# A change to a kernel

A Trainium2 kernel in raw Bass. Each change is traced through the code before it is run; then its result is given, and at the end why.

## The inputs

From the reference program:

~~~python
kernel_name = 'mk_audio_tower_d1_tok_audfeat512_r4_4b8731'
~~~

The reference program's inputs, by name, type and shape:

~~~text
x: float32 [32, 375, 128]
L0_tok_W: float32 [128, 128]
L0_tok_b: float32 [128]
L0_attn_Wu: float32 [384, 128]
L0_attn_bu: float32 [384]
L0_attn_Wv: float32 [384, 128]
L0_attn_bv: float32 [384]
L0_attn_Wo: float32 [128, 384]
L0_attn_bo: float32 [128]
L0_attn_Wp: float32 [128, 1]
L0_attn_bp: float32 [128]
L0_attn_Wl: float32 [3, 128, 128]
L0_attn_bl: float32 [3, 128]
L0_attn_Wr: float32 [384, 128]
L0_attn_br: float32 [384]
L0_ffn_Wg: float32 [128, 8]
L0_ffn_bg: float32 [8]
L0_ffn_W1: float32 [8, 128, 512]
L0_ffn_b1: float32 [8, 512]
L0_ffn_W2: float32 [8, 512, 128]
L0_ffn_b2: float32 [8, 128]
~~~

## The kernel

This version passes the check below. Parts that the changes do not touch are left out, as marked.

~~~python
from contextlib import ExitStack
import concourse.bass as bass
from concourse import mybir
F32 = mybir.dt.float32
F32R = mybir.dt.float32r
I32 = mybir.dt.int32
U32 = mybir.dt.uint32
ALU = mybir.AluOpType
ACT = mybir.ActivationFunctionType
P = 128
B, L, D = 32, 375, 128
K = 128
LO = L - K + 1
HALF = LO // 2
NB = 2
TOK = NB * LO
T = B // NB
PAIRS = T // 2
CH = 384
MC = CH // P
NE, FF = 8, 512
# ... lines 22 to 24 left out
SKEW = LO + HALF
LAGS = 512
Q = 64
# ... lines 28 to 37 stand in the diff
    o_dram = nc.dram_tensor("o_dram", [CH, B, LO], F32).ap()
    comb_dram = nc.dram_tensor("comb_dram", [2, NE * GROUPS, HALF], F32).ap()
    with ExitStack() as ctx:
        def sem(name):
            return ctx.enter_context(nc.semaphore(name))
        def in_sbuf(stack):
# ... lines 44 to 50 stand in the diff
        mean_mat = sb("mean_mat", [P, P])
        ident = sb("ident", [P, P])
        row_mean = sb("row_mean", [1, P])
# ... lines 54 to 61 stand in the diff
        idx_f = lb("idx_f", [P, LAGS])
        r_h = lb("r_h", [P, LAGS])
        r_sq = lb("r_sq", [P, LAGS])
        r_ms = lb("r_ms", [P, LAGS])
# ... lines 66 to 76 left out
        ee = [lb(f"ee{s}", [P, NB, LO - 1]) for s in range(2)]
        lag_stack.close()
        w1_hi = sb("w1_hi", [P, NE, FF], F32R)
# ... lines 80 to 86 stand in the diff
        xt = [fb(f"xt{s}", [P, NB, L]) for s in range(2)]
        tn = [fb(f"tn{s}", [P, 3, NB]) for s in range(2)]
        sc = [fb(f"sc{s}", [P, NB, L]) for s in range(2)]
        ht = [fb(f"ht{s}", [P, TOK]) for s in range(2)]
        sq1 = [fb(f"sq1{s}", [P, TOK]) for s in range(2)]
        lnv1 = [fb(f"lnv1{s}", [P, TOK]) for s in range(2)]
        y01 = [fb(f"y01{s}", [P, TOK]) for s in range(2)]
# ... lines 94 to 115 stand in the diff
        y02 = sb("y02", [P, TOK])
        ys2 = sb("ys2", [P, TOK])
# ... lines 118 to 127 left out
        es = sb("es", [HALF, GROUPS])
        pr = sb("pr", [HALF, 2, GROUPS])
        oh = sb("oh", [HALF, 2, GROUPS, NE])
# ... lines 131 to 144 stand in the diff
        z_done, tau_done, coef_steps = sem("z_done"), sem("tau_done"), sem("coef_steps")
        fold_mm, fold_hi, fold_lo = sem("fold_mm"), sem("fold_hi"), sem("fold_lo")
        lag_h, lag_sq, lag_ms, lag_rms = sem("lag_h"), sem("lag_sq"), sem("lag_ms"), sem("lag_rms")
        lag_copied, lag_staged, lag_r = sem("lag_copied"), sem("lag_staged"), sem("lag_r")
        lag_add, lag_inv, lag_g, lag_mm = sem("lag_add"), sem("lag_inv"), sem("lag_g"), sem("lag_mm")
        lag_out, lag_stored = sem("lag_out"), sem("lag_stored")
        x_in = [sem(f"x_in{s}") for s in range(2)]
        conv_steps, conv_done = sem("conv_steps"), sem("conv_done")
        h_done, xc_done, sq_done, var_done = sem("h_done"), sem("xc_done"), sem("sq_done"), sem("var_done")
        ln_done, y0_done, ys_done = sem("ln_done"), sem("y0_done"), sem("ys_done")
        nt_done, w_done, xn_done = sem("nt_done"), sem("w_done"), sem("xn_done")
        hi_done, lo_done = sem("hi_done"), sem("lo_done")
        stored1 = [sem(f"stored1{s}") for s in range(2)]
        uv_mm, uv_act = sem("uv_mm"), sem("uv_act")
        u_stored = [sem(f"u_stored{s}") for s in range(2)]
# ... lines 160 to 165 stand in the diff
        w2_hi_done, w2_lo_done = sem("w2_hi_done"), sem("w2_lo_done")
        uoh_in = [sem(f"uoh_in{s}") for s in range(2)]
        y_done, att_done, h2_done = sem("y_done"), sem("att_done"), sem("h2_done")
        xc2, sq2_done, var2, ln2, y0s, yss = (sem(n) for n in ("xc2", "sq2_done", "var2", "ln2", "y0s", "yss"))
        nt2_done, w2s, xn2_done, hi2, lo2 = (sem(n) for n in ("nt2_done", "w2s", "xn2_done", "hi2", "lo2"))
        gate_mm, gate_steps, gap_exp, comb_done, combT, cT_done = (
            sem(n) for n in ("gate_mm", "gate_steps", "gap_exp", "comb_done", "combT", "cT_done"))
        comb_stored = [sem(f"comb_stored{s}") for s in range(2)]
        cb_in = [sem(f"cb_in{s}") for s in range(2)]
        up_mm, hid_h, hid_l, down_mm = sem("up_mm"), sem("hid_h"), sem("hid_l"), sem("down_mm")
        scaled_done, added = sem("scaled_done"), sem("added")
        out_stored = [sem(f"out_stored{s}") for s in range(2)]
        H_CR, XN_CR, XC_CR, UV_CR, UM_CR, EV_CR, W_CR, DMA_CR = 4, 2, 2, 4, 14, 4, 1, 16
        def m(a, n):
            return mat_sb[:, a:a + n]
# ... lines 181 to 184 left out
        def _(sp):
            for s in range(2):
                sp.sem_inc(stored1[s], DMA_CR)
                sp.sem_inc(u_stored[s], DMA_CR)
# ... lines 189 to 194 stand in the diff
            for s in range(2):
                sp.dma_start(xt[s][:], x[:, NB * s:NB * s + NB, :]).then_inc(x_in[s], 16)
            def store_h(g):
                for s in range(2):
                    t = 2 * g + s
                    sp.wait_ge(h_done, H_CR + 2 * t + 2)
                    sp.dma_start(h_dram[bass.ds(t, 1)].rearrange("a p n -> (a p) n"), ht[s][:]).then_inc(stored1[s], 16)
            with sp.Fori(0, PAIRS - 1) as g:
                for s in range(2):
                    t = 2 * g + s
                    sp.wait_ge(conv_done, 2 * t + 2)
                    sp.dma_start(xt[s][:], x[:, bass.ds(NB * (t + 2), NB), :]).then_inc(x_in[s], 16)
                store_h(g)
            store_h(PAIRS - 1)
            sp.wait_ge(lag_out, MC)
# ... lines 210 to 235 stand in the diff
                    sp.dma_start(o_groups[bass.ds(3 * i + q, 1)].rearrange("a p q l -> (a p) q l"), ot[q][:]
                                 ).then_inc(o_stored[q], 16)
# ... lines 238 to 256 stand in the diff
                sp.wait_ge(cT_done, t + 1)
                sp.dma_start(comb_dram[s], cT[:]).then_inc(comb_stored[s], 16)
# ... lines 259 to 269 stand in the diff
                    t = 2 * i + s
                    if load:
# ... lines 272 to 283 left out
            for s in range(2):
                sp.wait_ge(out_stored[s], 16 * PAIRS)
        @block.gpsimd
        def _(pool):
            pool.sem_inc(h_done, H_CR)
            pool.memset(mean_mat[:], 1.0 / D).then_inc(consts, 1)
            pool.memset(row_mean[:], 1.0 / D).then_inc(consts, 1)
# ... lines 291 to 313 left out
            def pair(g, par, ahead=True):
                for s in range(2):
                    t = 2 * g + s
                    pool.wait_ge(y0_done, t + 1)
                    pool.tensor_tensor(sq1[s][:], y01[s][:], y01[s][:], ALU.mult).then_inc(ys_done, 1)
                if ahead:
                    scale_h(g + 1)
                for s in range(2):
                    t = 2 * g + s
                    pool.wait_ge(xn_done, XN_CR + t + 1)
                    if not isinstance(g, int) or g > 0:
                        pool.wait_ge(uv_mm, 14 * g)
# ... lines 326 to 336 left out
            pool.wait_ge(uv_act, UV_CR + 7 * T)
            for s in range(2):
                pool.wait_ge(u_stored[s], DMA_CR + 16 * PAIRS)
                pool.wait_ge(stored1[s], DMA_CR + 16 * PAIRS)
            def stage_v(i, first):
# ... lines 342 to 354 stand in the diff
                    if e == 0:
                        if not first:
                            pool.wait_ge(out_stored[s], 16 * i)
                        src = h2[s]
                    else:
                        pool.wait_ge(added, NE * t + e)
                        src = acc[s]
                    pool.tensor_tensor(acc[s][:], src[:], scaled[e % 2][:], ALU.add).then_inc(added, 1)
# ... lines 363 to 374 left out
        def _(pe):
# ... lines 376 to 379 left out
            pe.sem_inc(xc_done, XC_CR)
            pe.sem_inc(uv_mm, UM_CR)
            XC1, VAR1, UV = bank[0:2], bank[2:4], bank[4:8]
            NET = VAR1[1]
# ... lines 384 to 388 left out
            HU = UVG // 2
# ... lines 390 to 420 left out
            def project(g, par, ahead=True, net=None, last=False):
                for k in range(14):
# ... lines 423 to 435 left out
                    if c == 0:
                        pe.wait_ge(hi_done, t + 1)
                        pe.wait_ge(lo_done, t + 1)
                    pe.wait_ge(uv_act, 7 * t + c + 1)
                    ps = UV[(14 * par + k) % 4]
                    if c < MC:
                        split_product(ps[:, 0:TOK], uvg_hi[:, P * c:P * c + P], uvg_lo[:, P * c:P * c + P],
                                      hi, lo, True, True).then_inc(uv_mm, 1)
                    else:
# ... lines 445 to 448 left out
                        pe.matmul(ps[0:HALF, 0:CH], tl, uvg_hi[:, CH:2 * CH], start=False, stop=True
                                  ).then_inc(uv_mm, 1)
            net_ms(0)
            centred(0)
            variance(0, 1)
# ... lines 454 to 460 stand in the diff
            project(PAIRS - 2, 0, ahead=False)
            project(PAIRS - 1, 1, ahead=False, last=True)
            pe.wait_ge(uv_act, UV_CR + 7 * T)
            pe.wait_ge(lag_out, MC)
            def toeplitz(i):
                for r in range(GI):
                    if r == GI // 2:
# ... lines 468 to 474 stand in the diff
                        pe.wait_ge(v_staged, 3 * i + r // 4 + 1)
                    ps = bank[r % 4]
# ... lines 477 to 483 stand in the diff
            with pe.Fori(0, IT) as i:
# ... lines 485 to 497 stand in the diff
                if not (isinstance(t, int) and t < 1):
                    pe.wait_ge(xn2_done, t)
                pe.matmul(XC[:, 0:TOK], centre[:], h2[s][:], start=True, stop=True).then_inc(xc2, 1)
            def prep_var(t):
                pe.wait_ge(sq2_done, t + 1)
                pe.matmul(ATT[:, 0:TOK], mean_mat[:], sq2[:], start=True, stop=True).then_inc(var2, 1)
# ... lines 504 to 510 stand in the diff
                    ps = ATT[0:HALF, NE * q:NE * q + NE]
                    pe.matmul(ps, th, gh, start=True, stop=False)
                    pe.matmul(ps, th, gl, start=False, stop=False)
                    mm = pe.matmul(ps, tl, gh, start=False, stop=True)
                mm.then_inc(gate_mm, 1)
            def prep_turn(t):
                pe.wait_ge(comb_done, t + 1)
                pe.transpose(ATT[0:NE * GROUPS, 64:64 + HALF], comb[:].rearrange("p e g -> p (e g)"),
                             ident[0:HALF, 0:HALF]).then_inc(combT, 1)
            def down(t, k):
# ... lines 521 to 526 left out
                mm = split_product(DOWN[e % 2][:, 0:TOK], w2_hi[:, e, w], w2_lo[:, e, w],
                                   hid_hi[k % NR][:], hid_lo[k % NR][:], f == 0, f == FC - 1)
                mm.then_inc(down_mm, 1)
            def up(t, k, s):
                e, f = k // FC, k % FC
                if not (isinstance(t, int) and t == 0 and k < 4):
                    pe.wait_ge(hid_l, NE * FC * t + k - 3)
                split_product(UP[k % 4][:, 0:TOK], w1_hi[:, e, P * f:P * f + P], w1_lo[:, e, P * f:P * f + P],
# ... lines 535 to 551 stand in the diff
                        down(t, k - LAG)
                    elif not first:
                        down(t - 1, NE * FC + k - LAG)
# ... lines 555 to 563 stand in the diff
                for s in range(2):
                    tile(2 * i + s, s)
            tile(T - 2, 0)
# ... lines 567 to 570 left out
        def _(act):
            act.sem_inc(uv_act, UV_CR)
            act.sem_inc(toep_out, EV_CR)
# ... lines 574 to 576 left out
            UV, NET = bank[4:8], bank[3]
            act.activation(coef[:, 0], UV[2][:, 0:B], ACT.Sigmoid, bias=tok_bias[:], scale=0.1).then_inc(tau_done, 1)
            HU = UVG // 2
            act.wait_ge(iota_done, 3)
            act.activation(r_h[:], idx_f[:], ACT.Identity, bias=col(C_BP), scale=col(C_WP)).then_inc(lag_h, 1)
            act.wait_ge(lag_h, 1)
            act.activation(r_sq[:], r_h[:], ACT.Square).then_inc(lag_sq, 1)
# ... lines 584 to 589 stand in the diff
                act.activation(sq1[s][:], bank[s][:, 0:TOK], ACT.Square).then_inc(sq_done, 1)
            def rstd(g, rms=None):
                act.preload_act_table_set("natural_log_exp_and_others")
                for s in range(2):
# ... lines 594 to 596 left out
                    act.activation(lnv1[s][:], bank[2 + s][:, 0:TOK], ACT.Ln, bias=eps_col[:]).then_inc(ln_done, 1)
# ... lines 598 to 602 left out
            def project(g, par, ahead=True, net=None, last=False):
                for k in range(14):
                    if ahead and k in (9, 10):
                        square(g + 2, k - 9)
                    if net is not None and k == 4:
                        act.wait_ge(lag_mm, net + 1)
                        act.activation(r_h[:], NET[:, 0:LAGS], ACT.Identity, bias=b_layer[:]).then_inc(lag_h, 1)
# ... lines 610 to 619 left out
                    if c == 0:
                        act.wait_ge(u_stored[s], 16 * g + DMA_CR)
                    act.wait_ge(uv_mm, UM_CR + 7 * t + c + 1)
                    if c < MC:
# ... lines 624 to 630 stand in the diff
                        act.dma_start(u_dram[bass.ds(t, 1)].rearrange("a p m n -> (a p) m n"), ut[s][:]
                                      ).then_inc(u_stored[s], 16)
# ... lines 633 to 640 left out
                rstd(2 * j + 2)
                project(2 * j + 1, 1, net=j)
# ... lines 643 to 663 stand in the diff
                act.activation(sq2[:], XC[:, 0:TOK], ACT.Square).then_inc(sq2_done, 1)
            def prep_rstd(t):
                act.wait_ge(var2, t + 1)
                act.activation(lnv2[:], ATT[:, 0:TOK], ACT.Ln, bias=eps_col[:]).then_inc(ln2, 1)
# ... lines 668 to 673 left out
            def prep_hi(t, s):
                act.wait_ge(xn2_done, t + 1)
                if not (isinstance(t, int) and t < 2):
                    act.wait_ge(up_mm, NE * FC * (t - 1))
                act.activation(hl3[s][:, 0], xn2[:], ACT.Copy, bias=1.0).then_inc(hi2, 1)
# ... lines 679 to 694 stand in the diff
                    if not (isinstance(t, int) and t == 0 and k < NR):
                        act.wait_ge(down_mm, j - NR + 1)
                    act.activation(hid_hi[k % NR][:], bank[k % 4][:, 0:TOK], ACT.Relu).then_inc(hid_h, 1)
            act.preload_act_table_set("natural_log_exp_and_others")
# ... lines 699 to 706 stand in the diff
                    tile(2 * i + s, s, True)
            tile(T - 2, 0, True)
            tile(T - 1, 1, False)
        @block.vector
# ... lines 711 to 716 stand in the diff
            dve.wait_ge(iota_done, 2)
            dve.tensor_copy(idx_f[:], idx_i[:]).then_inc(iota_done, 1)
# ... lines 719 to 729 left out
            for j in range(1, 7):
                step(dve.scalar_tensor_tensor(den[:, j], pw[:, j], 1.0, den[:, j - 1], ALU.add, ALU.mult))
                step(dve.tensor_tensor(pw[:, j + 1], pw[:, j], pw[:, j], ALU.mult))
            step(dve.tensor_scalar(coef[:, 1], pw[:, 7], -1.0, None, ALU.mult))
            step(dve.reciprocal(coef[:, 2], den[:, 6]))
            HU = UVG // 2
            for k in range(2):
# ... lines 737 to 742 stand in the diff
            def net_norm(l):
                dve.wait_ge(lag_rms, l + 1)
# ... lines 745 to 748 left out
                dve.scalar_tensor_tensor(r_g[:], r_h[:], 0.0, r_inv[:], ALU.max, ALU.mult).then_inc(lag_g, 1)
            def conv(i):
                for s in range(2):
# ... lines 752 to 754 left out
                    dve.tensor_copy(tn[s][:], coef[:, :, bass.ds(NB * t, NB)]).then_inc(conv_steps, 1)
                    for b in range(NB):
                        if b == 0:
                            dve.wait_ge(conv_steps, 5 * t + 1)
                        dve.scalar_tensor_tensor(ee[s][:, b], xt[s][:, b, 0:LO - 1], tn[s][:, 1, b:b + 1],
                                                 xt[s][:, b, K:L], ALU.mult, ALU.add).then_inc(conv_steps, 1)
                        dve.tensor_tensor_scan(sc[s][:, b, 0:K], tn[s][:, 0, b:b + 1].to_broadcast([P, K]),
                                               xt[s][:, b, 0:K], 0.0, ALU.mult, ALU.add).then_inc(conv_steps, 1)
# ... lines 763 to 767 left out
            def norm1(g, par):
# ... lines 769 to 781 left out
                for s in range(2):
                    t = 2 * g + s
                    dve.wait_ge(hi_done, t + 1)
                    dve.scalar_tensor_tensor(hl1[par][s][:, 1], xn1[s][:], 1.0, hl1[par][s][:, 0].bitcast(F32),
                                             ALU.add, ALU.subtract).then_inc(lo_done, 1)
# ... lines 787 to 790 left out
            with dve.Fori(0, 3) as j:
# ... lines 792 to 795 left out
                norm1(2 * j + 2, 0)
# ... lines 797 to 809 stand in the diff
                        dve.wait_ge(w1_hi_done, i + 1)
                        w = bass.ds(i, 1)
# ... lines 812 to 823 stand in the diff
                dve.wait_ge(uoh_in[s], 80 * (i + 1))
                if not (isinstance(t, int) and t < 2):
# ... lines 826 to 828 left out
            def prep_nt(t):
                dve.wait_ge(yss, t + 1)
                dve.scalar_tensor_tensor(nt2[:], ATT[:, 0:TOK], LN_EPS, ys2[:], ALU.add, ALU.mult).then_inc(nt2_done, 1)
            def prep_w(t):
                dve.wait_ge(nt2_done, t + 1)
                dve.scalar_tensor_tensor(nt2[:], nt2[:], -3.0, y02[:], ALU.add, ALU.mult).then_inc(w2s, 1)
            def prep_xn(t):
                dve.wait_ge(w2s, t + 1)
                if not (isinstance(t, int) and t < 1):
                    dve.wait_ge(lo2, t)
                dve.scalar_tensor_tensor(xn2[:], XC[:, 0:TOK], -0.5, nt2[:], ALU.mult, ALU.mult).then_inc(xn2_done, 1)
            def prep_lo(t, s):
                dve.wait_ge(hi2, t + 1)
                dve.scalar_tensor_tensor(hl3[s][:, 1], xn2[:], 1.0, hl3[s][:, 0].bitcast(F32), ALU.add, ALU.subtract
                                         ).then_inc(lo2, 1)
            G_A = 2
            route_steps, top_steps = sem("route_steps"), sem("top_steps")
            def prep_top(t):
                dve.wait_ge(gate_mm, t + 1)
                dve.tensor_copy(lg[:], ATT[0:HALF, 0:NE * GROUPS].rearrange("p (g e) -> p g e", e=NE)
                                ).then_inc(gate_steps, 1)
                dve.wait_ge(gate_steps, G_A * t + 1)
                dve.memset(turn[:], 0.0)
                for g in range(GROUPS):
                    dve.max(top[:, g], lg[:, g]).then_inc(top_steps, 1)
            def prep_index(t):
                dve.wait_ge(top_steps, 8 * t + GROUPS)
                dve.memset(turn[:], 0.0)
                for g in range(GROUPS):
                    dve.max_index(topi[:, g], top[:, g], lg[:, g]).then_inc(top_steps, 1)
                dve.tensor_tensor(gap[:], top[:, :, 1], top[:, :, 0], ALU.subtract).then_inc(gate_steps, 1)
            def prep_comb(t):
                S = 8
                def bc(v):
                    return v.unsqueeze(2).to_broadcast([HALF, GROUPS, NE])
                dve.wait_ge(top_steps, 8 * t + 8)
                dve.tensor_copy(topf[:], topi[:]).then_inc(route_steps, 1)
                dve.wait_ge(gap_exp, t + 1)
                dve.tensor_scalar(es[:], ed[:], 1.0, None, ALU.add).then_inc(route_steps, 1)
                dve.wait_ge(route_steps, S * t + 2)
                dve.reciprocal(pr[:, 0], es[:]).then_inc(route_steps, 1)
                dve.wait_ge(route_steps, S * t + 3)
                dve.tensor_tensor(pr[:, 1], ed[:], pr[:, 0], ALU.mult).then_inc(route_steps, 1)
                for j in range(2):
                    dve.tensor_tensor(oh[:, j], iota_e[0:HALF], bc(topf[:, :, j]), ALU.is_equal).then_inc(route_steps, 1)
                dve.wait_ge(route_steps, S * t + 6)
                for j in range(2):
                    dve.tensor_tensor(oh[:, j], oh[:, j], bc(pr[:, j]), ALU.mult).then_inc(route_steps, 1)
                dve.wait_ge(route_steps, S * t + 8)
                if not (isinstance(t, int) and t < 1):
                    dve.wait_ge(combT, t)
                dve.tensor_tensor(comb[:].rearrange("p e g -> p g e"), oh[:, 0], oh[:, 1], ALU.add).then_inc(comb_done, 1)
            def prep_turn(t):
                dve.wait_ge(combT, t + 1)
                dve.tensor_copy(cT[:], ATT[0:NE * GROUPS, 64:64 + HALF]).then_inc(cT_done, 1)
            def scale(t, e, s, i):
                dve.wait_ge(down_mm, NE * FC * t + FC * e + FC)
                dve.wait_ge(cb_in[s], 16 * i + 16)
                if not (isinstance(t, int) and t == 0 and e < 2):
                    dve.wait_ge(added, NE * t + e - 1)
# ... lines 889 to 913 stand in the diff
                    dve.wait_ge(hid_h, j + 1)
                    if not (isinstance(t, int) and t == 0 and k < NR):
                        dve.wait_ge(down_mm, j - NR + 1)
                    dve.scalar_tensor_tensor(hid_lo[k % NR][:], bank[k % 4][:, 0:TOK], 0.0,
                                             hid_hi[k % NR][:].bitcast(F32), ALU.max, ALU.subtract
                                             ).then_inc(hid_l, 1)
                    if k % FC == 3:
                        if k > 4:
# ... lines 922 to 942 stand in the diff
                for s in range(2):
                    tile(2 * i + s, s, i)
            tile(T - 2, 0, PAIRS - 1)
            tile(T - 1, 1, PAIRS - 1, prep=False)
            scale(T - 1, NE - 1, 1, PAIRS - 1)
def kernel(**inputs):
# ... lines 949 to 952 left out
    def lay(v):
        return np.ascontiguousarray(v)
    def by_part(v):
        return v.reshape(-1, P).T
    arrays = {
        "x_t": lay(a["x"].transpose(2, 0, 1)),
# ... lines 959 to 966 stand in the diff
        "rows": lay(np.concatenate([a["L0_attn_bu"], a["L0_attn_bv"], a["L0_ffn_bg"]])[None]),
        "b1": lay(a["L0_ffn_b1"]),
        "w1": lay(a["L0_ffn_W1"].transpose(1, 0, 2)),
# ... lines 970 to 977 left out
~~~

## The check

Each version is built for the chip and then run in the instruction-level simulator with its race detector on. The run must end, and the outputs must be finite and agree with the reference within bounds. A version can fail by a data race, a semaphore race, a deadlock, NaN or inf, wrong values, a read of memory that it has not written, or a refusal by the build. The simulator fills memory that was never written with NaN and refuses most reads of bytes that still belong to an earlier tile.

## Change 1, to the kernel above

~~~diff
--- before.py
+++ after.py
@@ -28,10 +28,10 @@
 QG = 4
 GR = CH // QG
 IT, GI = NE, GR // NE
-M_TOK, M_L0, M_R, M_UVG, M_O, M_END = 0, 128, 512, 896, 1672, 2056
+M_TOK, M_L0, M_R, M_UVG, M_END = 0, 128, 512, 896, 1672
 UVG = 2 * CH + NE
 C_TOKB, C_WP, C_BP, C_BL, C_BR, C_BO, C_B2, C_END = 0, 1, 2, 3, 6, 9, 10, 18
-def build(nc, x, feat, mats, cols, rows, b1, w1, w2, out):
+def build(nc, x, feat, mats, wo, cols, rows, b1, w1, w2, out):
     h_dram = nc.dram_tensor("h_dram", [T, P, TOK], F32).ap()
     u_dram = nc.dram_tensor("u_dram", [T, P, MC, TOK], F32).ap()
     lag_dram = nc.dram_tensor("lag_dram", [CH, LAGS], F32).ap()
@@ -44,7 +44,7 @@
             return lambda name, shape, dt=F32: stack.enter_context(nc.sbuf_tensor(name, shape, dt))
         bank = [ctx.enter_context(nc.psum_tensor(f"bank{i}", [P, 512], F32)) for i in range(8)]
         sb = in_sbuf(ctx)
-        mat_sb = sb("mat_sb", [P, M_END])
+        wo_sb = sb("wo_sb", [P, MC, P])
         col_sb = sb("col_sb", [P, C_END])
         row_sb = sb("row_sb", [1, UVG])
         centre = sb("centre", [P, P])
@@ -54,8 +54,8 @@
         eps_col = sb("eps_col", [P, 1])
         one_col = sb("one_col", [P, 1])
         iota_e = sb("iota_e", [P, GROUPS, NE])
-        uvg_hi = sb("uvg_hi", [P, UVG], F32R)
-        uvg_lo = sb("uvg_lo", [P, UVG], F32R)
+        gate_hi = sb("gate_hi", [P, NE], F32R)
+        gate_lo = sb("gate_lo", [P, NE], F32R)
         lag_stack = ExitStack()
         lb = in_sbuf(lag_stack)
         idx_i = lb("idx_i", [P, LAGS], I32)
@@ -80,7 +80,7 @@
         w1_lo = sb("w1_lo", [P, NE, FF], F32R)
         early = ExitStack()
         eb = in_sbuf(early)
-        V = eb("V", [HALF, 2, CH, B])
+        V = eb("V", [HALF, CH, 2, B])
         first = ExitStack()
         fb = in_sbuf(first)
         iota_i = fb("iota_i", [P, GROUPS, NE], I32)
@@ -94,22 +94,27 @@
         xn1 = [fb(f"xn1{s}", [P, TOK]) for s in range(2)]
         hl1 = [[fb(f"hl1{par}{s}", [P, 2, TOK], F32R) for s in range(2)] for par in range(2)]
         ut = [fb(f"ut{s}", [P, MC, TOK]) for s in range(2)]
+        uvg_hi = fb("uvg_hi", [P, UVG], F32R)
+        uvg_lo = fb("uvg_lo", [P, UVG], F32R)
+        mat_sb = fb("mat_sb", [P, M_END])
         first.close()
         third = ExitStack()
         hb = in_sbuf(third)
-        TR = 4
+        TR = 6
         skew = [hb(f"skew{r}", [P, QG, Q + Q + SKEW]) for r in range(TR)]
         ot = [hb(f"ot{q}", [P, 4, LO]) for q in range(3)]
-        vst = [hb(f"vst{q}", [HALF, 2, 16, B]) for q in range(3)]
+        vst = [hb(f"vst{q}", [HALF, 16, 2, B]) for q in range(3)]
         w1_raw = hb("w1_raw", [P, FF])
-        b1_raw = hb("b1_raw", [1, FF])
+        b1_raw = row_sb[:, 0:FF]
         third.close()
         early.close()
         w2_hi = sb("w2_hi", [P, NE, FF], F32R)
         w2_lo = sb("w2_lo", [P, NE, FF], F32R)
-        uu = [sb(f"uu{s}", [P, MC, TOK]) for s in range(2)]
+        w2_raw = [sb(f"w2_raw{k}", [P, FF]) for k in range(2)]
+        uu0, hh0 = sb("uu0", [P, MC, TOK]), sb("hh0", [P, TOK])
+        uu = [uu0, sb("uu1", [P, MC, TOK])]
         oo = [sb(f"oo{s}", [P, MC, TOK]) for s in range(2)]
-        hh = [sb(f"hh{s}", [P, TOK]) for s in range(2)]
+        hh = [hh0, sb("hh1", [P, TOK])]
         h2 = [sb(f"h2{s}", [P, TOK]) for s in range(2)]
         sq2 = sb("sq2", [P, TOK])
         lnv2 = sb("lnv2", [P, TOK])
@@ -131,14 +136,12 @@
         comb = sb("comb", [HALF, NE, GROUPS])
         cT = sb("cT", [NE * GROUPS, HALF])
         cb = [sb(f"cb{s}", [P, NE, TOK]) for s in range(2)]
-        staging = ExitStack()
-        w2_raw = [in_sbuf(staging)(f"w2_raw{k}", [P, FF]) for k in range(2)]
-        staging.close()
         NR = 4
         hid_hi = [sb(f"hid_hi{r}", [P, TOK], F32R) for r in range(NR)]
         hid_lo = [sb(f"hid_lo{r}", [P, TOK], F32R) for r in range(NR)]
         scaled = [sb(f"scaled{r}", [P, TOK]) for r in range(2)]
         acc = [sb(f"acc{s}", [P, TOK]) for s in range(2)]
+        wo_in = sem("wo_in")
         mats_in, cols_in, feat_in = sem("mats_in"), sem("cols_in"), sem("feat_in")
         consts = sem("consts")
         iota_done = sem("iota_done")
@@ -160,6 +163,7 @@
         skew_in = [sem(f"skew_in{r}") for r in range(TR)]
         v_staged = sem("v_staged")
         toep_mm, toep_out, skew_ready = sem("toep_mm"), sem("toep_out"), sem("skew_ready")
+        skew_wide = sem("skew_wide")
         o_stored = [sem(f"o_stored{q}") for q in range(3)]
         w1_in, w1_mm, w1_hi_done, w1_lo_done = (sem(n) for n in ("w1_in", "w1_mm", "w1_hi_done", "w1_lo_done"))
         w2_in = [sem(f"w2_in{k}") for k in range(2)]
@@ -189,6 +193,7 @@
             for q in range(3):
                 sp.sem_inc(o_stored[q], DMA_CR)
             sp.dma_start(mat_sb[:], mats).then_inc(mats_in, 16)
+            sp.dma_start(wo_sb[:], wo).then_inc(wo_in, 16)
             sp.dma_start(col_sb[:], cols).then_inc(cols_in, 16)
             sp.dma_start(row_sb[:], rows).then_inc(cols_in, 16)
             sp.dma_start(featT[:], feat).then_inc(feat_in, 16)
@@ -210,26 +215,41 @@
             sp.dma_start(lag_dram.rearrange("(m p) n -> p m n", p=P), lag_sb[:]).then_inc(lag_stored, 16)
             sp.wait_ge(lag_stored, 16)
             def load_skew(g, r):
-                width = SKEW + Q
-                dst = skew[r][0:Q, :, Q:Q + width] if r % 2 == 0 else skew[r][Q:P, :, 0:width]
-                src = bass.AP(lag_dram.tensor, lag_dram.offset + QG * g * LAGS, [[1, Q], [LAGS, QG], [1, width]])
-                sp.dma_start(dst, src).then_inc(skew_in[r], 16)
+                if r % 2 == 0:
+                    n, width, dst = Q, SKEW + Q, skew[r % TR][0:Q, :, Q:Q + SKEW + Q]
+                else:
+                    n, width = Q // 2, SKEW + Q + Q // 2
+                    dst = skew[r % TR][Q:Q + n, :, 0:width]
+                src = bass.AP(lag_dram.tensor, lag_dram.offset + QG * g * LAGS, [[1, n], [LAGS, QG], [1, width]])
+                sp.dma_start(dst, src).then_inc(skew_in[r % TR], 16)
             def load_w1(e):
                 sp.dma_start(w1_raw[:], w1[:, bass.ds(e, 1)].rearrange("p a n -> p (a n)")).then_inc(w1_in, 16)
-                sp.dma_start(b1_raw[:], b1[bass.ds(e, 1), :]).then_inc(w1_in, 16)
+                sp.dma_start(b1_raw, b1[bass.ds(e, 1), :]).then_inc(w1_in, 16)
+            def load_w2(i):
+                for k in range(2):
+                    sp.dma_start(w2_raw[k][:], w2[:, bass.ds(2 * i - NE + k, 1)].rearrange("p a n -> p (a n)")
+                                 ).then_inc(w2_in[k], 16)
             o_groups = o_dram.rearrange("(n q c) b l -> n (c b) q l", q=4, c=QG)
+            sp.wait_ge(lo_done, T)
             for s in range(2):
-                sp.wait_ge(u_stored[s], DMA_CR + 16 * PAIRS)
                 sp.wait_ge(stored1[s], DMA_CR + 16 * PAIRS)
-            sp.wait_ge(uv_mm, UM_CR + 7 * T)
             for r in range(TR):
+                if r == 4:
+                    for s in range(2):
+                        sp.wait_ge(u_stored[s], DMA_CR + 16 * PAIRS)
+                    sp.wait_ge(uv_mm, UM_CR + 7 * T)
                 load_skew(r, r)
             load_w1(0)
-            def toeplitz(i, more):
+            def toeplitz(i, more, second=False):
                 for q in range(3):
-                    for r in range(TR):
-                        if more or q < 2:
-                            g = GI * i + 4 * q + r
+                    if second and q == 1:
+                        sp.wait_ge(v_staged, 12)
+                        if not isinstance(i, int):
+                            sp.wait_ge(w2_lo_done, 2 * i - NE + W_CR)
+                        load_w2(i)
+                    for r in range(4 * q, 4 * q + 4):
+                        if more or r < GI - TR:
+                            g = GI * i + r
                             sp.wait_ge(toep_mm, g + 1)
                             load_skew(g + TR, r)
                     sp.wait_ge(toep_out, EV_CR + GI * i + 4 * q + 4)
@@ -238,19 +258,27 @@
                 if more:
                     sp.wait_ge(w1_mm, i + 1)
                     load_w1(i + 1)
-            with sp.Fori(0, IT - 1) as i:
+            def load_uh(t, s):
+                sp.dma_start(uu[s][:], u_dram[bass.ds(t, 1)].rearrange("a p m n -> (a p) m n")).then_inc(uoh_in[s], 16)
+                sp.dma_start(hh[s][:], h_dram[bass.ds(t, 1)].rearrange("a p n -> (a p) n")).then_inc(uoh_in[s], 16)
+            def load_o(t, s):
+                for c in range(MC):
+                    sp.dma_start(oo[s][:, c].rearrange("p (b l) -> p b l", b=NB),
+                                 o_dram[P * c:P * c + P, bass.ds(NB * t, NB), :]).then_inc(uoh_in[s], 16)
+            with sp.Fori(0, IT // 2) as i:
                 toeplitz(i, True)
-            toeplitz(IT - 1, False)
-            for k in range(2):
-                sp.dma_start(w2_raw[k][:], w2[:, k]).then_inc(w2_in[k], 16)
+            with sp.Fori(IT // 2, IT - 1) as i:
+                toeplitz(i, True, True)
+            load_uh(0, 0)
+            sp.wait_ge(w2_lo_done, 6 + W_CR)
+            toeplitz(IT - 1, False, True)
+            sp.wait_ge(v_staged, 3 * IT)
+            load_uh(1, 1)
             for q in range(3):
                 sp.wait_ge(o_stored[q], DMA_CR + 16 * IT)
             def load_uoh(t, s):
-                sp.dma_start(uu[s][:], u_dram[bass.ds(t, 1)].rearrange("a p m n -> (a p) m n")).then_inc(uoh_in[s], 16)
-                for c in range(MC):
-                    sp.dma_start(oo[s][:, c].rearrange("p (b l) -> p b l", b=NB),
-                                 o_dram[P * c:P * c + P, bass.ds(NB * t, NB), :]).then_inc(uoh_in[s], 16)
-                sp.dma_start(hh[s][:], h_dram[bass.ds(t, 1)].rearrange("a p n -> (a p) n")).then_inc(uoh_in[s], 16)
+                load_uh(t, s)
+                load_o(t, s)
             def spread_comb(t, s, i):
                 if not (isinstance(t, int) and t < 2):
                     sp.wait_ge(scaled_done, NE * (t - 1))
@@ -259,11 +287,8 @@
                 sp.wait_ge(comb_stored[s], 16 * i + 16)
                 flat = bass.AP(comb_dram.tensor, comb_dram.offset + s * NE * TOK, [[0, P], [1, NE * TOK]])
                 sp.dma_start(cb[s][:].rearrange("p e n -> p (e n)"), flat).then_inc(cb_in[s], 16)
-            load_uoh(0, 0)
-            load_uoh(1, 1)
-            for e in range(2, NE):
-                sp.wait_ge(w2_lo_done, e - 1)
-                sp.dma_start(w2_raw[e % 2][:], w2[:, e]).then_inc(w2_in[e % 2], 16)
+            load_o(0, 0)
+            load_o(1, 1)
             spread_comb(0, 0, 0)
             def tiles(i, prep_last, load):
                 for s in range(2):
@@ -342,13 +367,14 @@
                 for q in range(3):
                     if not first:
                         pool.wait_ge(toep_mm, GI * i + 4 * q + 4 - GI)
-                    pool.tensor_copy(vst[q][:], V[:, :, bass.ds(48 * i + 16 * q, 16), :]).then_inc(v_staged, 1)
+                    pool.tensor_copy(vst[q][:], V[:, bass.ds(48 * i + 16 * q, 16)]).then_inc(v_staged, 1)
             stage_v(0, True)
             with pool.Fori(1, IT) as i:
                 stage_v(i, False)
             def gated(t, s, i):
                 pool.wait_ge(uoh_in[s], 80 * (i + 1))
-                pool.tensor_tensor(uu[s][:], uu[s][:], oo[s][:], ALU.mult).then_inc(y_done, 1)
+                for c in range(MC):
+                    pool.tensor_tensor(uu[s][:, c], uu[s][:, c], oo[s][:, c], ALU.mult).then_inc(y_done, 1)
             def experts(t, s, i, more, first):
                 for e in range(NE):
                     pool.wait_ge(scaled_done, NE * t + e + 1)
@@ -454,7 +480,7 @@
             centred(1)
             variance(1, None)
             pe.wait_ge(tau_done, 1)
-            pe.wait_ge(fold_lo, 2)
+            pe.wait_ge(fold_lo, 3)
             with pe.Fori(0, 3) as j:
                 project(2 * j, 0)
                 project(2 * j + 1, 1, net=j)
@@ -468,7 +494,7 @@
                         pe.wait_ge(w1_in, 32 * i + 32)
                         pe.wait_ge(w1_lo_done, i + W_CR)
                         pe.matmul(bank[4][:], centre[:], w1_raw[:], start=True, stop=False)
-                        pe.matmul(bank[4][:], row_mean[:], b1_raw[:], start=False, stop=True).then_inc(w1_mm, 1)
+                        pe.matmul(bank[4][:], row_mean[:], b1_raw, start=False, stop=True).then_inc(w1_mm, 1)
                     pe.wait_ge(skew_ready, GI * i + r + 1)
                     pe.wait_ge(toep_out, GI * i + r + 1)
                     if r % 4 == 0:
@@ -477,7 +503,7 @@
                     for k in range(2):
                         for c in range(QG):
                             mm = pe.matmul(ps[32 * c:32 * c + 32, 0:LO],
-                                           vst[r // 4][:, k, QG * (r % 4) + c, :],
+                                           vst[r // 4][:, QG * (r % 4) + c, k, :],
                                            skew[r % TR][0:HALF, c, Q + HALF * k:Q + HALF * k + LO],
                                            start=k == 0, stop=k == 1, skip_group_check=True)
                     mm.then_inc(toep_mm, 1)
@@ -485,13 +511,14 @@
                 toeplitz(i)
             pe.wait_ge(toep_out, EV_CR + GR)
             pe.wait_ge(w1_lo_done, W_CR + NE)
+            pe.wait_ge(wo_in, 16)
             UP, DOWN, ATT, XC = bank[0:4], bank[4:6], bank[6], bank[7]
             def prep_att(t, s):
-                pe.wait_ge(y_done, t + 1)
                 if not (isinstance(t, int) and t < 1):
                     pe.wait_ge(cT_done, t)
                 for c in range(MC):
-                    mm = pe.matmul(ATT[:, 0:TOK], m(M_O + P * c, P), uu[s][:, c], start=c == 0, stop=c == MC - 1)
+                    pe.wait_ge(y_done, MC * t + c + 1)
+                    mm = pe.matmul(ATT[:, 0:TOK], wo_sb[:, c], uu[s][:, c], start=c == 0, stop=c == MC - 1)
                 mm.then_inc(att_done, 1)
             def prep_xc(t, s):
                 pe.wait_ge(h2_done, t + 1)
@@ -504,7 +531,7 @@
             def prep_gate(t, s):
                 pe.wait_ge(hi2, t + 1)
                 pe.wait_ge(lo2, t + 1)
-                gh, gl = uvg_hi[:, 2 * CH:UVG], uvg_lo[:, 2 * CH:UVG]
+                gh, gl = gate_hi[:], gate_lo[:]
                 for q in range(GROUPS):
                     th = hl3[s][:, 0, HALF * q:HALF * q + HALF]
                     tl = hl3[s][:, 1, HALF * q:HALF * q + HALF]
@@ -535,17 +562,22 @@
                               hl3[s][:, 0], hl3[s][:, 1], True, True).then_inc(up_mm, 1)
             LAG = 3
             def tile(t, s, prep=True, first=False):
+                d = 3 if first else 0
                 for k in range(NE * FC):
+                    if first and k == 1:
+                        prep_gate(0, 0)
+                    if first and k == 3:
+                        prep_turn(0)
                     if prep:
-                        if k == 1:
+                        if k == 1 + d:
                             prep_att(t + 1, 1 - s)
-                        if k == 5:
+                        if k == 5 + d:
                             prep_xc(t + 1, 1 - s)
-                        if k == 8:
+                        if k == 8 + d:
                             prep_var(t + 1)
-                        if k == 19:
+                        if k == 19 + d:
                             prep_gate(t + 1, 1 - s)
-                        if k == 26:
+                        if k == 26 + d:
                             prep_turn(t + 1)
                     up(t, k, s)
                     if k >= LAG:
@@ -555,9 +587,9 @@
             prep_att(0, 0)
             prep_xc(0, 0)
             prep_var(0)
-            prep_gate(0, 0)
-            prep_turn(0)
-            pe.wait_ge(w2_lo_done, NE)
+            pe.wait_ge(w2_lo_done, W_CR + NE)
+            pe.wait_ge(hi2, 1)
+            pe.wait_ge(lo2, 1)
             tile(0, 0, first=True)
             tile(1, 1)
             with pe.Fori(1, PAIRS - 1) as i:
@@ -584,6 +616,7 @@
             for k in range(2):
                 act.wait_ge(fold_mm, k + 1)
                 act.activation(uvg_hi[:, k * HU:(k + 1) * HU], UV[k][:, 0:HU], ACT.Copy).then_inc(fold_hi, 1)
+            act.activation(gate_hi[:], UV[1][:, HU - NE:HU], ACT.Copy).then_inc(fold_hi, 1)
             def square(g, s):
                 t = 2 * g + s
                 act.wait_ge(xc_done, XC_CR + t + 1)
@@ -624,7 +657,7 @@
                         act.activation(ut[s][:, c], ps[:, 0:TOK], ACT.Silu).then_inc(uv_act, 1)
                     else:
                         q = c - MC
-                        act.activation(V[:, q % 2, :, bass.ds(NB * t + q // 2, 1)].rearrange("p c a -> p (c a)"),
+                        act.activation(V[:, :, q % 2, bass.ds(NB * t + q // 2, 1)].rearrange("p c a -> p (c a)"),
                                        ps[0:HALF, 0:CH], ACT.Silu).then_inc(uv_act, 1)
                     if c == MC:
                         act.wait_ge(uv_act, UV_CR + 7 * t + MC)
@@ -643,21 +676,39 @@
             rstd(PAIRS - 1, 3)
             project(PAIRS - 2, 0, ahead=False)
             project(PAIRS - 1, 1, ahead=False, last=True)
-            def toeplitz(i):
+            def widen(i, r):
+                b = skew[r % TR]
+                act.wait_ge(skew_in[r % TR], 16 * (2 * i + r // TR) + 16)
+                act.activation(b[Q + 32:P, :, 0:SKEW + Q], b[Q:Q + 32, :, 32:SKEW + Q + 32], ACT.Copy
+                               ).then_inc(skew_wide, 1)
+            def toeplitz(i, more, second=False):
                 for r in range(GI):
                     if r % 4 == 0:
                         act.wait_ge(o_stored[r // 4], 16 * i + DMA_CR)
                     act.wait_ge(toep_mm, GI * i + r + 1)
                     act.activation(ot[r // 4][:, r % 4, ::-1], bank[r % 4][:, 0:LO], ACT.Copy).then_inc(toep_out, 1)
+                    if r % 2 == 1:
+                        if r + 2 < GI:
+                            widen(i, r + 2)
+                        elif more:
+                            widen(i + 1, 1)
                     if r == GI // 2:
                         act.wait_ge(w1_mm, i + 1)
                         act.activation(w1_hi[:, bass.ds(i, 1)].rearrange("p a n -> p (a n)"), bank[4][:], ACT.Copy
                                        ).then_inc(w1_hi_done, 1)
-            with act.Fori(0, IT) as i:
-                toeplitz(i)
-            for e in range(NE):
-                act.wait_ge(w2_in[e % 2], 16 * (e // 2) + 16)
-                act.activation(w2_hi[:, e], w2_raw[e % 2][:], ACT.Copy).then_inc(w2_hi_done, 1)
+                    if second and r in (8, 10):
+                        k = (r - 8) // 2
+                        act.wait_ge(w2_in[k], 16 * (i - IT // 2) + 16)
+                        act.activation(w2_hi[:, bass.ds(2 * i - NE + k, 1)].rearrange("p a n -> p (a n)"), w2_raw[k][:],
+                                       ACT.Copy).then_inc(w2_hi_done, 1)
+            for s in range(2):
+                act.wait_ge(u_stored[s], DMA_CR + 16 * PAIRS)
+            widen(0, 1)
+            with act.Fori(0, IT // 2) as i:
+                toeplitz(i, True)
+            with act.Fori(IT // 2, IT - 1) as i:
+                toeplitz(i, True, True)
+            toeplitz(IT - 1, False, True)
             ATT, XC = bank[6], bank[7]
             def prep_sq(t):
                 act.wait_ge(xc2, t + 1)
@@ -679,16 +730,19 @@
             def prep_exp(t):
                 act.wait_ge(gate_steps, 2 * t + 2)
                 act.activation(ed[:], gap[:], ACT.Exp).then_inc(gap_exp, 1)
-            def tile(t, s, prep):
+            def tile(t, s, prep, first=False):
+                d = 3 if first else 0
                 for k in range(NE * FC):
+                    if first and k == 3:
+                        prep_exp(0)
                     if prep:
-                        if k == 6:
+                        if k == 6 + d:
                             prep_sq(t + 1)
-                        if k == 9:
+                        if k == 9 + d:
                             prep_rstd(t + 1)
-                        if k == 16:
+                        if k == 16 + d:
                             prep_hi(t + 1, 1 - s)
-                        if k == 23:
+                        if k == 23 + d:
                             prep_exp(t + 1)
                     j = NE * FC * t + k
                     act.wait_ge(up_mm, j + 1)
@@ -699,8 +753,7 @@
             prep_sq(0)
             prep_rstd(0)
             prep_hi(0, 0)
-            prep_exp(0)
-            tile(0, 0, True)
+            tile(0, 0, True, True)
             tile(1, 1, True)
             with act.Fori(1, PAIRS - 1) as i:
                 for s in range(2):
@@ -711,6 +764,7 @@
         def _(dve):
             dve.sem_inc(xn_done, XN_CR)
             dve.sem_inc(w1_lo_done, W_CR)
+            dve.sem_inc(w2_lo_done, W_CR)
             dve.memset(eps_col[:], LN_EPS)
             dve.wait_ge(cols_in, 32)
             dve.tensor_scalar(tok_bias[:], col(C_TOKB), 0.1, -3.0, ALU.mult, ALU.add).then_inc(coef_steps, 1)
@@ -737,6 +791,9 @@
                 dve.wait_ge(fold_hi, k + 1)
                 dve.tensor_tensor(uvg_lo[:, k * HU:(k + 1) * HU], bank[4 + k][:, 0:HU],
                                   uvg_hi[:, k * HU:(k + 1) * HU].bitcast(F32), ALU.subtract).then_inc(fold_lo, 1)
+            dve.wait_ge(fold_hi, 3)
+            dve.tensor_tensor(gate_lo[:], bank[5][:, HU - NE:HU], gate_hi[:].bitcast(F32), ALU.subtract
+                              ).then_inc(fold_lo, 1)
             def net_copy(l):
                 dve.wait_ge(lag_ms, l + 1)
                 dve.tensor_copy(r_ms[:], bank[3][:, 0:LAGS]).then_inc(lag_copied, 1)
@@ -797,13 +854,14 @@
                 net_copy(j + 1)
             norm1(PAIRS - 1, 1)
             net_norm(3)
-            def toeplitz(i):
+            def toeplitz(i, second=False):
                 for r in range(GI):
                     b = skew[r % TR]
-                    dve.wait_ge(skew_in[r % TR], 16 * (3 * i + r // TR) + 16)
                     if r % 2 == 0:
+                        dve.wait_ge(skew_in[r % TR], 16 * (2 * i + r // TR) + 16)
                         ins = dve.tensor_copy(b[Q:P, :, Q:Q + SKEW], b[0:Q, :, 2 * Q:2 * Q + SKEW])
                     else:
+                        dve.wait_ge(skew_wide, GI // 2 * i + (r + 1) // 2)
                         ins = dve.tensor_copy(b[0:Q, :, Q:Q + SKEW], b[Q:P, :, 0:SKEW])
                     ins.then_inc(skew_ready, 1)
                     if r == GI // 2 + 2:
@@ -812,12 +870,18 @@
                         dve.tensor_tensor(w1_lo[:, w].rearrange("p a n -> p (a n)"), bank[4][:],
                                           w1_hi[:, w].rearrange("p a n -> p (a n)").bitcast(F32), ALU.subtract
                                           ).then_inc(w1_lo_done, 1)
-            with dve.Fori(0, IT) as i:
+                if second:
+                    for k in range(2):
+                        e = 2 * i - NE + k
+                        w = bass.ds(e, 1)
+                        dve.wait_ge(w2_hi_done, e + 1)
+                        dve.tensor_tensor(w2_lo[:, w].rearrange("p a n -> p (a n)"), w2_raw[k][:],
+                                          w2_hi[:, w].rearrange("p a n -> p (a n)").bitcast(F32), ALU.subtract
+                                          ).then_inc(w2_lo_done, 1)
+            with dve.Fori(0, IT // 2) as i:
                 toeplitz(i)
-            def split_w2(e):
-                dve.wait_ge(w2_hi_done, e + 1)
-                dve.tensor_tensor(w2_lo[:, e], w2_raw[e % 2][:], w2_hi[:, e].bitcast(F32), ALU.subtract
-                                  ).then_inc(w2_lo_done, 1)
+            with dve.Fori(IT // 2, IT) as i:
+                toeplitz(i, True)
             ATT, XC = bank[6], bank[7]
             def prep_h2(t, s, i):
                 dve.wait_ge(att_done, t + 1)
@@ -889,25 +953,33 @@
                 dve.scalar_tensor_tensor(scaled[e % 2][:], bank[4 + e % 2][:, 0:TOK], col(C_B2 + e), cb[s][:, e],
                                          ALU.add, ALU.mult).then_inc(scaled_done, 1)
             def tile(t, s, i, prep=True, first=False):
+                d = 3 if first else 0
                 for k in range(NE * FC):
+                    if first and k == 1:
+                        prep_top(0)
+                        prep_index(0)
+                    if first and k == 2:
+                        prep_comb(0)
+                    if first and k == 3:
+                        prep_turn(0)
                     if prep:
-                        if k == 3:
+                        if k == 3 + d:
                             prep_h2(t + 1, 1 - s, i if s == 0 else i + 1)
-                        if k == 12:
+                        if k == 12 + d:
                             prep_nt(t + 1)
-                        if k == 13:
+                        if k == 13 + d:
                             prep_w(t + 1)
-                        if k == 14:
+                        if k == 14 + d:
                             prep_xn(t + 1)
-                        if k == 17:
+                        if k == 17 + d:
                             prep_lo(t + 1, 1 - s)
-                        if k == 20:
+                        if k == 20 + d:
                             prep_top(t + 1)
-                        if k == 21:
+                        if k == 21 + d:
                             prep_index(t + 1)
-                        if k == 24:
+                        if k == 24 + d:
                             prep_comb(t + 1)
-                        if k == 28:
+                        if k == 28 + d:
                             dve.wait_ge(comb_stored[s], 16 * i + 16)
                             prep_turn(t + 1)
                     j = NE * FC * t + k
@@ -922,21 +994,11 @@
                             scale(t, k // FC - 1, s, i)
                         elif not first:
                             scale(t - 1, NE - 1, 1 - s, i if s == 1 else i - 1)
-            for e in range(3):
-                split_w2(e)
             prep_h2(0, 0, 0)
-            for e in range(3, 6):
-                split_w2(e)
             prep_nt(0)
             prep_w(0)
             prep_xn(0)
-            split_w2(6)
             prep_lo(0, 0)
-            split_w2(7)
-            prep_top(0)
-            prep_index(0)
-            prep_comb(0)
-            prep_turn(0)
             tile(0, 0, 0, first=True)
             tile(1, 1, 0)
             with dve.Fori(1, PAIRS - 1) as i:
@@ -959,8 +1021,8 @@
         "feat": lay(a["x"][:, -1, :].T),
         "mats": lay(np.concatenate(
             [a["L0_tok_W"].T, *(w.T for w in a["L0_attn_Wl"]), a["L0_attn_Wr"].T, a["L0_attn_Wu"].T,
-             a["L0_attn_Wv"].T, a["L0_ffn_Wg"],
-             a["L0_attn_Wo"].T.reshape(MC, P, P).transpose(1, 0, 2).reshape(P, CH)], axis=1)),
+             a["L0_attn_Wv"].T, a["L0_ffn_Wg"]], axis=1)),
+        "wo": lay(a["L0_attn_Wo"].T.reshape(MC, P, P).transpose(1, 0, 2)),
         "cols": lay(np.concatenate(
             [by_part(a[n]) for n in ("L0_tok_b", "L0_attn_Wp", "L0_attn_bp", "L0_attn_bl", "L0_attn_br",
                                      "L0_attn_bo", "L0_ffn_b2")], axis=1)),
~~~

### Trace

1. Hunks in order.
 - Constants and `build`: M_O leaves `mats`; `wo` becomes an input.
 - Persistent SBUF: `wo_sb`, `gate_hi` and `gate_lo` replace `mat_sb` and `uvg_*`.
 - `V` becomes [HALF, CH, 2, B]; `uvg_*` and `mat_sb` go to the end of `first`; TR goes 4→6; `vst` is reshaped; `b1_raw` aliases `row_sb`.
 - `w2_raw` moves over `V`; `uu0` and `hh0` are placed right behind it.
 - Semaphores: `wo_in`, `skew_wide`, and a credit on `w2_lo_done`.
 - SP: half-height odd skew loads, `load_w2`, early `load_uh`, split `load_o`.
 - Pool: V index, `gated` per c. PE: `fold_lo` 3, `wo_sb`, gate operands, first-tile routing.
 - ACT: `gate_hi`, `widen`, w2 split. DVE: `gate_lo`, `skew_wide`, w2 split, first-tile routing shifted by 3.

2. Space. LO=248, HALF=124, TOK=496, SKEW=372.
 - Base: 1536+72+3104+4·512+4+4+128+32+32 = 6960.
 - w1: 32768. V: 384·2·32·4 = 98304.
 - Third: skew 6·8000=48000, ot 11904, vst 12288, w1_raw 2048, so 74240.
 - Sum: 212272 bytes. Usable is about 208 KiB = 212992. Even 64-byte padding of the small tiles adds only 240, so it fits.

3. Does an early skew load hit live `first` data? Offsets in `first`, with padding left out: xn1 ends at 32016, hl1 32016–47888, ut to 59792, uvg to 66000, mat_sb to 72688. Skew 0–3 cover 0–32000.
 - SP now waits `lo_done` T and `stored1`. The lo instruction is the last reader of xn1; sc, sq1, lnv1 and y01 feed it; ht is covered by `stored1`.
 - Skew 4 and 5 (32000–48000) touch hl1 and the front of ut, behind `if r == 4:` with `u_stored` and `uv_mm`. Both groups are ordered.

4. The other overlays of `first`.
 - ot (48000–59904) lies on ut and the first bytes of uvg; ACT waits `u_stored` before `widen(0, 1)`, hence before any ot write, and before each ot write it waits `toep_mm`, which PE raises only after its last projection.
 - vst (59904–72192) lies on uvg and mat_sb; Pool waits `uv_act` UV_CR+7T, after the last projection matmul. The lag matmuls that read M_R stand in left-out lines; what is printed places that gap inside the k loop ahead of the projection matmul, and PE finishes in program order.
 - w1_raw overlaps mat_sb's last bytes; SP waited `lag_out` and `uv_mm`. b1_raw over `row_sb`: the biases appear to be fold inputs, though their reader is left out; PE is past all projection by then.

5. Is the odd skew complete? The load puts lag[p+j] in rows 64–95, columns 0–467. `widen` fills rows 96–127, columns 0–435, from columns 32–467: row Q+32+p gets lag[p+32+j], as wanted. DVE copies columns 0–371 to rows 0–63 at 64–435. The matmul reads up to 64+124+248=436. The largest source index is 31+467=498, under 512. The even copy reads 128–499, all loaded. No NaN is reached.

6. Counts. Each slot serves two r per i: r=1 waits 16, r=7 waits 32, at i=1 r=1 waits 48; agreed. `skew_wide` rises 6 per i; DVE waits 6i+(r+1)//2, 1 to 6. ACT issues r=1 before the loop, then r+2 after each odd r, and at r=11 the next trip's 1; the last trip skips it through `more`. The final trip loads only r<6, filling r=6–11.

7. Can the ring deadlock? `widen(i, r+2)` needs the load that SP issues at r−4; SP's earlier `toep_out` waits concern rows before that, already evacuated. At i=4, q=1 SP waits `v_staged` 12, from Pool's trip 3, which needs `toep_mm` at most 36. No cycle.

8. w2 over V. Stages 0–3 free channels 0–191, bytes 0–49151 in the new layout. w2_hi, w2_lo, w2_raw, uu0 and hh0 end at 16384·2+4096+5952+1984 = 44800. uu1 crosses 49152, and its load follows `v_staged` 3·IT. In the old layout this would fail; the new one frees a prefix.
 - w2 waits: i=5 needs 3 = credit 1 plus two splits; before i=7, 7. ACT waits `w2_in` 16(i−4)+16, 64 at last. DVE's final count is 9, and PE waits W_CR+NE=9.

9. `uoh_in` totals 32+48=80, the value Pool waits for. `load_o` follows all `o_stored`, so no o_dram read precedes its store. `y_done` is now 3 per tile, PE waits MC·t+c+1; any other waiter would be in left-out lines.

10. First tile. PE does up(0), then prep_gate at k=1; DVE at k=1 takes top and index; ACT at k=3, needing only up 0–2, gives gap_exp; DVE at k=2 makes comb; PE turns at k=3; DVE copies cT at k=3. PE's prep_att(1) at k=4 needs `cT_done` 1. The shifted end: PE turn at 29 needs DVE comb at 27, which needs ACT exp at 26 and DVE index at 24. Acyclic. ATT reuse follows lo2, then comb_done, then cT_done.

11. gate_hi reads `UV[1][:, HU-NE:HU]`, bank 5 columns 380–387, the gate columns. ACT issues it right after the second fold copy; DVE's k=1 subtract waits only `fold_hi` 2 and also reads bank 5. Nothing orders these two reads. Does it fail? No byte is written by either, so values cannot differ by order; but the Trainium skill says ScalarE and VectorE reading one bank and quadrant together raise a collision on the chip. Whether this check reports read against read is not settled by the printed text. PE's next write to bank 5 is held by `fold_lo` 3. This remains a possible B.

12. Operands: ACT copies 32 partitions from 64 to 96, aligned; `wo_sb[:, c]` is [128,128]; PE waits `wo_in`. gate_hi and gate_lo keep F32R and are complete before `fold_lo` 3.

13. Weighing: every overlay, count and shape closes. The riskiest new access is w2_raw and uu0 over `V`, closed by `sp.wait_ge(v_staged, 12)` with the reordered V. The one open place is the read-against-read on bank 5, with no write involved. The forecast is a pass, with a bank conflict as the main alternative.

Verdict before the run: it passes the check (chance of passing: 66 in 100).

### Result

The version failed with a data race.

~~~text
PsumBankConflict: PSUM bank conflict (core 0): DVE READ(bank5) and the earlier Activation READ(bank5) both use PSUM bank 5, partitions 0-31, and nothing orders them: the earlier instruction is Activation instruction #6 and engine DVE is only synchronized with Activation instructions through #5.
Prior Instruction I-3728 : ACT Activation out=[dt.float32r@gate_hi_set:[[8, 128], [1, 8]]] in=[dt.float32@bank5_set+380:[[512, 128], [1, 8]], 0, 1, 0] func=ActivationFunctionType.Copy  update:S[fold_hi]++1
Current Instruction I-5325 : DVE TensorTensor wait:S[fold_hi]>=2 out=[dt.float32r@uvg_lo_set+388:[[776, 128], [1, 388]]] in=[dt.float32@bank5_set:[[512, 128], [1, 388]], dt.float32@uvg_hi_set+388:[[776, 128], [1, 388]]] op=AluOpType.subtract  update:S[fold_lo]++1
~~~

## Trying a fix

Step 11 found this fault: Activation instruction #6, which updates `fold_hi` and reads `bank5_set+380`, is the `gate_hi` copy, and the DVE subtract waits only `fold_hi` >= 2, so it knows ACT through #5. The new copy needs to end before the `k = 1` subtract; its wait must count three increments, while `k = 0` keeps one.

~~~diff
--- before.py
+++ after.py
@@ -789,5 +789,5 @@
             HU = UVG // 2
             for k in range(2):
-                dve.wait_ge(fold_hi, k + 1)
+                dve.wait_ge(fold_hi, 2 * k + 1)
                 dve.tensor_tensor(uvg_lo[:, k * HU:(k + 1) * HU], bank[4 + k][:, 0:HU],
                                   uvg_hi[:, k * HU:(k + 1) * HU].bitcast(F32), ALU.subtract).then_inc(fold_lo, 1)
~~~

The waits become 1 for bank 4 and 3 for bank 5, so both DVE reads of bank 5 follow the `gate_hi` copy. ACT reaches its third increment behind `fold_mm` 2, which needs no DVE fold subtraction, and its earlier waits need none either, so no cycle arises. PE still waits `fold_lo` 3. The risk left is a second fault that this early stop hid in the overlays of `V` and `first` or in the shifted first tile; their printed counts close. Chance of passing: 77 in 100.

The patched version passed the check.

The run confirms that the changed count clears the conflict and that no second fault stops the check; the patched version was not run on a chip. It cures the fault, giving up only the overlap of the `gate_hi` copy with the second `uvg_lo` subtract. The later `dve.wait_ge(fold_hi, 3)` is now redundant. The forecast's "needs no DVE fold subtraction" rests partly on PE's fold lines, which are left out.

## Why change 1 failed

Two engines may not access one PSUM bank and quadrant at once, reads included, whichever columns they touch. The Trainium skill's PSUM page measured a ScalarE read against a VectorE read: it raises `PSUM_COLLISION`, and colliding readers mostly get wrong data. Before the change, the wait `k + 1` covered ACT's only printed fold read of each bank. This overlap was not run on a chip.

The trace in hindsight. Step 11 found the exact pair, then left it open at "Whether this check reports read against read is not settled by the printed text", and step 13 ranked it only "as the main alternative" to a pass. The first is true of the check's words; the error was in the weighing. Its argument that "values cannot differ by order" does not hold on a chip, where colliding reads mostly return wrong data. With the rule that step 11 cited, the missing order was reason enough to forecast a failure.

Step 4's "the biases appear to be fold inputs" remains an inference, since their reader is left out. The trace named no other fault, and the run of the patched version showed none.

To carry over. When a change adds another ScalarE or VectorE read of a PSUM bank, recheck every existing wait that lets the other engine into that bank. Where the two accesses share a quadrant, they must be ordered, for instance by letting that wait's count cover the new read or by letting the new read itself wait for the other engine's access, even if both only read.
